# A change to a kernel

A Trainium2 kernel in raw Bass. Each change is traced through the code before it is run; then its result is given, and at the end why.

## The inputs

From the reference program:

~~~python
kernel_name = 'mk_adaln_ffn_d1_seqx_r4_2280d0'
~~~

The reference program's inputs, by name, type and shape:

~~~text
x: float32 [64, 64, 512]
cond_2048: float32 [64, 512]
L0_cond_coupling: float32 [512, 512]
L0_cond_bias: float32 [512]
L0_ffn_gate_w: float32 [8, 512]
L0_ffn_gate_bias: float32 [8]
L0_ffn_shared_gw: float32 [1408, 512]
L0_ffn_shared_dw: float32 [512, 704]
L0_ffn_up_w: float32 [8, 704, 512]
L0_ffn_down_w: float32 [8, 512, 352]
~~~

## The kernel

This version passes the check below. Parts that the changes do not touch are left out, as marked.

~~~python
from contextlib import ExitStack
import numpy as np
import concourse.bass as bass
from concourse import mybir
F32 = mybir.dt.float32
F16 = mybir.dt.float16
I32 = mybir.dt.int32
ACT = mybir.ActivationFunctionType
ALU = mybir.AluOpType
AXIS = mybir.AxisListType
P = 128
B, T, N = 64, 64, 512
NC = N // P
E = 8
H = 352
TOKENS = B * T
TILES = TOKENS // P
STEPS = P // B
STAGES = 4
GS = STEPS * STAGES
UP = NC * 2 * H
HK = [(k, min(P, H - k)) for k in range(0, H, P)]
WC = UP + len(HK) * N
DT, EPS, ALPHA, BETA, CLAMP = 0.01, 0.08, 0.7, 0.8, 20.0
STEP = [DT / 2, DT / 2, DT, DT / 6]
SW = 2.0 ** 8
SX = 2.0 ** 11
ST = 2.0 ** 15
SH = 2.0 ** 4
ROW = N + 1 + E
IOW = 16 * -(-ROW // 16)
REGION = TOKENS + P
NO_ROWS = E * REGION
TAGS = 4
SLOTS = (TOKENS * 2 + E * (P - 1)) // P + 1
GROUPS = (2,) * 16
FIRST_OF = [sum(GROUPS[:g]) for g in range(len(GROUPS) + 1)]
GM = max(GROUPS)
assert FIRST_OF[-1] == TILES
def full_tiles(tiles):
    return -(-(2 * P * tiles - E * (P - 1)) // P)
def group_of(tile):
    return sum(first <= tile for first in FIRST_OF[1:])
def listed_groups(n):
    return sum(first < n - 1 for first in FIRST_OF[1:])
PIECES = [(c, min(N, UP - c), P) for c in range(0, UP, N)] + [(UP + k * N, N, HK[k][1]) for k in range(len(HK))]
PT = 2 * len(PIECES)
FIRST = NC + 1
WTILES = (E + 2) // 2
STG = 3
PIECES_OF = (3,2,2,2,2,3,2,2)
PIECES_AT = [range(sum(PIECES_OF[:i]), sum(PIECES_OF[:i + 1])) for i in range(GS)]
BY_POOL = [n in [at[-1] for at in PIECES_AT] for n in range(PT)]
assert PT % STG == 0
SPLIT_LATE = (0, 5, 6)
ROUTE_FIRST = [((), (), (), (), ()),
               ((0,), (1,), (2,), (3,), (4,)),
               ((5,), (6,), (7,), (8,), (9,)),
# ... lines 59 to 63 left out
ROUTE_SECOND = [((), (), (), (25,), (26,)),
# ... lines 65 to 71 left out
ROUTE_LAST = [((), (), (), (), ()),
# ... lines 73 to 79 left out
NROUTE, ENTER = 44, 33
def route_of(tile):
    if tile == TILES:
        return len(GROUPS) - 1, ROUTE_LAST
    if tile in FIRST_OF[1:]:
        return group_of(tile - 1), ROUTE_FIRST
    if tile - 1 in FIRST_OF[1:]:
        return group_of(tile - 2), ROUTE_SECOND
    return None
X_AT, X0 = [], [0]
for n in range(TILES + 1):
    ready = full_tiles(FIRST_OF[listed_groups(n)])
    X_AT.append(2 if n > WTILES and ready >= X0[n] + (3 if n == TILES else 2) else 0)
    X0.append(X0[n] + X_AT[n])
XTILE = X_AT.index(2)
assert all(X_AT[XTILE:])
XFIRST = X0[TILES + 1]
JOBS0 = [0, 0]
JOB_OF = []
# ... lines 99 to 103 left out
    def __init__(self, tile, jobs=None, xjobs=None):
        self.tile = tile
        self.jobs0 = JOBS0[tile] if jobs is None else jobs
        self.x0 = X0[tile] if xjobs is None else xjobs
    def tiles(self, per, off=0, local=0):
        return per * (self.tile + off) + local
    def jobs(self, j):
        return self.jobs0 + j
    def xjobs(self, x, per=1, local=0):
        return per * (self.x0 + x) + local
ENDING = Pos(TILES)
def tail_pos(it):
    return Pos(TILES + 1, JOBS0[TILES + 1] + 2 * it, XFIRST + 2 * it)
NTAIL = (SLOTS - XFIRST) // 2
assert SLOTS % 2 == 0
def build(nc, drive, cond, rows, coupling, bias, gate, gate_bias, up, down, out, xs):
    with ExitStack() as ctx:
        def sb(name, shape, dt=F32):
            return ctx.enter_context(nc.sbuf_tensor(name, shape, dt))
        def pb(name, shape, dt=F32):
            return ctx.enter_context(nc.psum_tensor(name, shape, dt))
        w = sb("w", [P, E + 2, 2, WC], F16)
        cw = sb("cw", [P, 2, NC, N], F16)
        gw = sb("gw", [P, 2, NC, E], F16)
        gb = sb("gb", [P, E])
# ... lines 129 to 137 left out
        qp = sb("qp", [P, 2, NC, P], F16)
        hid = sb("hid", [P, H])
        ht = sb("ht", [P, 2, len(HK), P], F16)
        io = sb("io", [P, 2, GM, IOW])
        res = sb("res", [P, N])
        x_t = [sb(f"x_t{i}", [P, 2 * NC, P], F16) for i in range(2)]
        y = [sb(f"y{i}", [P, N]) for i in range(2)]
        ident = sb("ident", [P, P])
        upper = sb("upper", [P, P], F16)
        ones = sb("ones", [P, P], F16)
# ... lines 148 to 150 left out
        fresh, upto, first_at, away, here = (sb(k, [P, E]) for k in "fresh upto first_at away here".split())
        unit = sb("unit", [P, E])
        steps_of = sb("steps_of", [P, GM])
        best, which, part = (sb(k, [P, GM]) for k in "best which part".split())
# ... lines 155 to 158 left out
        cols = sb("cols", [P, 6 + TAGS])
# ... lines 160 to 174 left out
        tanh, cube = tanh_bank[:, 0], tanh_bank[:, 1]
        RANK, TOTAL, LIST = 0, GM * E, GM * E + E
        names = ("blank cond_in consts_in consts set_up zeroed bias_rdy "
                 "w_in0 w_in1 w_in2 w_in3 w_in4 w_hi w_lo w_scaled w_lo_pool "
                 "tanh_rdy th_rdy tl_rdy sq_rdy rk_mm cubic_rdy base_rdy next_raw q_rdy "
                 "v_rdy w_rdy p_rdy p0_rdy half_base ref_rdy ref2_rdy z_rdy third_rdy drv_in0 drv_in1 d_rdy "
                 "qsum psum1 psum3 psum3a psum4 qh_rdy qp_rdy "
                 "up_mm sg_rdy h_rdy ht_mm hth_rdy hts_rdy y_mm lg_mm sc_rdy route "
                 "chosen_rdy rank_mm idx_rdy list_rdy list_mm todo_rdy "
                 "rows_rdy tags_rdy sending sent10 sent11 sent20 sent21 stored res_in res_rdy "
                 "x_t_in0 x_t_in1 tag_in0 tag_in1 tag_in2 tag_in3 y_rdy y_free fill_rdy fill_in filled_up").split()
        s = {n: ctx.enter_context(nc.semaphore(n)) for n in names}
        stage_buf = [x_t[0][:].rearrange("p a c -> p (a c)").bitcast(F32), y[0][:],
                     x_t[1][:].rearrange("p a c -> p (a c)").bitcast(F32)]
        def all_sent(eng, groups):
            for odd in range(2):
                tiles = sum(GROUPS[odd:groups:2])
                if tiles:
                    eng.wait_ge(s[f"sent1{odd}"], 16 * tiles)
                    eng.wait_ge(s[f"sent2{odd}"], 16 * tiles)
        def p_ready(eng, pos, i):
            k, st = i % STAGES, i // STAGES
            if k == 0:
                eng.wait_ge(s["p0_rdy"], pos.tiles(STEPS, 0, st + 1))
            else:
                eng.wait_ge(s["p_rdy"], pos.tiles(3 * STEPS, 0, 3 * st + k))
        def piece(pos, n):
            which, (c, cols, pp) = n // len(PIECES), PIECES[n % len(PIECES)]
            e = which + (2 * (pos.tile - 1) if pos.tile else E)
            h0 = HK[(c - UP) // N][0] if c >= UP else 0
            src = up[e, :, c:c + cols] if c < UP else down[e, h0:h0 + pp, :]
            return src, pp, cols, w[0:pp, e, 0, c:c + cols], w[0:pp, e, 1, c:c + cols]
        def split_wait(eng, pos, n):
            if n < 0 and pos.tile == 0:
                eng.wait_ge(s["w_lo"], STG + n + 1)
                return
            off, n = (0, n) if n >= 0 else (-1, n + PT)
            upto = sum(BY_POOL[m] == BY_POOL[n] for m in range(n + 1))
            if BY_POOL[n]:
                eng.wait_ge(s["w_lo_pool"], pos.tiles(sum(BY_POOL), off, upto))
            else:
                eng.wait_ge(s["w_lo"], pos.tiles(PT - sum(BY_POOL), off, FIRST + upto))
        def all_split(eng, tiles):
            eng.wait_ge(s["w_lo"], FIRST + tiles * (PT - sum(BY_POOL)) if tiles else NC)
            if tiles:
                eng.wait_ge(s["w_lo_pool"], tiles * sum(BY_POOL))
        def piece_load(eng, pos, n):
            src, pp, cols, _, _ = piece(pos, n)
            b = n % STG
            split_wait(eng, pos, n - STG)
            eng.dma_start(stage_buf[b][0:pp, 0:cols], src).then_inc(s[f"w_in{b}"], 16)
        def piece_hi(eng, pos, n):
            _, pp, cols, hi, _ = piece(pos, n)
            b = n % STG
            eng.wait_ge(s[f"w_in{b}"], pos.tiles(PT // STG * 16, 0, 16 * (n // STG + 2)))
            eng.activation(hi, stage_buf[b][0:pp, 0:cols], ACT.Copy, scale=SW).then_inc(s["w_hi"], 1)
            if BY_POOL[n]:
                eng.activation(stage_buf[b][0:pp, 0:cols], stage_buf[b][0:pp, 0:cols], ACT.Copy,
                               scale=SW).then_inc(s["w_scaled"], 1)
        def piece_lo(eng, pos, n):
            _, pp, cols, hi, lo = piece(pos, n)
            b = n % STG
            if BY_POOL[n]:
                eng.wait_ge(s["w_scaled"], pos.tiles(sum(BY_POOL), 0, sum(BY_POOL[:n + 1])))
                eng.tensor_tensor(lo, stage_buf[b][0:pp, 0:cols], hi, ALU.subtract).then_inc(s["w_lo_pool"], 1)
                return
            eng.wait_ge(s["w_hi"], pos.tiles(PT, 0, FIRST + n + 1))
            eng.scalar_tensor_tensor(lo, stage_buf[b][0:pp, 0:cols], SW, hi, ALU.mult,
                                     ALU.subtract).then_inc(s["w_lo"], 1)
        first_buf = stage_buf + [qp[:].rearrange("p a b c -> p (a b c)").bitcast(F32), hid[:]]
        first_pieces = [(coupling[:, k, :], N, cw[:, 0, k, :], cw[:, 1, k, :]) for k in range(NC)]
        first_pieces.append((gate, NC * E, gw[:, 0].rearrange("p a b -> p (a b)"), gw[:, 1].rearrange("p a b -> p (a b)")))
        block = ctx.enter_context(nc.Block())
        @block.sync
        def _(sp):
            sp.dma_start(q[0][:], cond).then_inc(s["cond_in"], 16)
            for n, (src, cols, _, _) in enumerate(first_pieces):
                sp.dma_start(first_buf[n][:, 0:cols], src).then_inc(s[f"w_in{n}"], 16)
            sp.dma_start(bias_sb[:], bias).then_inc(s["consts_in"], 16)
            sp.dma_start(gb[:], gate_bias.rearrange("(a n) -> a n", a=1).to_broadcast([P, E])).then_inc(s["consts_in"], 16)
            for t in range(STEPS):
                sp.dma_start(drv[t][:], drive[t]).then_inc(s[f"drv_in{t}"], 16)
            sp.wait_ge(s["zeroed"], 1)
            sp.dma_start(out[TOKENS:TOKENS + P, :], res[:]).then_inc(s["blank"], 16)
            sp.wait_ge(s["set_up"], 1)
            sp.dma_start(xs[NO_ROWS:NO_ROWS + P, :], io[:, 0, 0, 0:ROW]).then_inc(s["stored"], 16)
            def drive_in(pos, st):
                t = pos.tiles(STEPS, 0, st + STEPS)
                sp.wait_ge(s["qsum"], pos.tiles(3 * STEPS, 0, 3 * st + 2))
                sp.dma_start(drv[st][:], drive[t]).then_inc(s[f"drv_in{st}"], 16)
            def expert_rows_in(pos, x, row):
                slot = pos.xjobs(x)
                if slot >= 2:
                    sp.wait_ge(s["up_mm"], JOB_OF[slot - 2] + 1)
                sp.dma_start_transpose(x_t[slot % 2][:], xs[bass.ds(row, P), 0:N].bitcast(F16)).then_inc(
                    s[f"x_t_in{slot % 2}"], 16)
# ... lines 271 to 279 left out
            def rows_of_state(pos):
                g = group_of(pos.tile - 1)
                j = pos.tile - 1 - FIRST_OF[g]
                sp.wait_ge(s["qp_rdy"], pos.tiles(STEPS))
                if g >= 2 and j == 0:
                    sp.wait_ge(s[f"sent1{g % 2}"], 16 * sum(GROUPS[g % 2:g:2]))
                    sp.wait_ge(s[f"sent2{g % 2}"], 16 * sum(GROUPS[g % 2:g:2]))
                sp.dma_start_transpose(io[:, g % 2, j, 0:N].bitcast(F16).rearrange("p (c n) -> p c n", n=P),
                                       qp[:].rearrange("p a k t -> p (a k t)")).then_inc(s["rows_rdy"], 16)
# ... lines 289 to 294 left out
            def rows_of(pos, x0, x1):
                return listed(pos, x0, x1, 0, NO_ROWS)
            def experts_of(pos, x0, x1):
                return listed(pos, x0, x1, SLOTS, E - 1)
            def residual_in(pos):
                r0 = pos.tiles(P, -1)
                sp.wait_ge(s["stored"], pos.tiles(16))
                sp.dma_start(res[:], rows[r0:r0 + P, :]).then_inc(s["res_in"], 16)
            def result_out(pos):
                r0 = pos.tiles(P, -1)
                sp.wait_ge(s["res_rdy"], pos.tiles(1))
                sp.dma_start(out[r0:r0 + P, :], res[:]).then_inc(s["stored"], 16)
            def tile_part(pos, chain, weights, ffn, experts, last=False):
                if ffn:
                    rows_of_state(pos)
                if experts:
                    listed_now = listed_groups(pos.tile)
                    sp.wait_ge(s["todo_rdy"], listed_now)
                    row = rows_of(pos, 0, 3 if last else 2)
                    all_sent(sp, listed_now)
                    expert_rows_in(pos, 0, row[0])
                    e = experts_of(pos, 0, 3 if last else 2)
                for i in range(GS):
                    if weights:
                        for n in PIECES_AT[i]:
                            piece_load(sp, pos, n)
                    if ffn and i == 1:
                        residual_in(pos)
                    if chain and i == 3:
                        drive_in(pos, 0)
                    if experts and i == 3:
                        expert_rows_in(pos, 1, row[1])
                        expert_tags_in(pos, 0, row[0], e[0])
                    if ffn and i == 6:
                        result_out(pos)
                    if chain and i == 7:
                        drive_in(pos, 1)
                    if experts and i == 7:
                        expert_tags_in(pos, 1, row[1], e[1])
                    if last and i == 6:
                        all_sent(sp, len(GROUPS))
                        sp.dma_start(io[:, 0, 0, 0:ROW], xs[NO_ROWS:NO_ROWS + P, :]).then_inc(s["fill_in"], 16)
                    if last and i == 7:
                        expert_rows_in(pos, 2, row[2])
                return (row[2], e[2]) if last else None
            for n in range(TILES):
                if n == 1:
                    sp.wait_ge(s["blank"], 16)
                if n == XTILE:
                    all_split(sp, WTILES)
                tile_part(Pos(n), n < TILES - 1, n < WTILES, n > 0, X_AT[n] > 0)
            third_job = tile_part(ENDING, False, False, True, True, True)
            sp.wait_ge(s["todo_rdy"], len(GROUPS))
            pos = tail_pos(0)
            expert_rows_in(pos, 1, rows_of(pos, 1, 2)[1])
            expert_tags_in(pos, 0, *third_job)
            sp.wait_ge(s["filled_up"], 16 * E)
            sp.wait_ge(s["todo_rdy"], len(GROUPS) + 1)
            for it in range(1, NTAIL):
                pos = tail_pos(it)
# ... lines 355 to 364 left out
        def _(pool):
# ... lines 366 to 393 left out
            def stage(pos, i):
                k, st = i % STAGES, i // STAGES
                g, t = pos.tiles(GS, 0, i), pos.tiles(STEPS, 0, st)
                pool.wait_ge(s["q_rdy"], g + 1)
                if k == 0:
                    pool.wait_ge(s["d_rdy"], t + 1)
                    tt(ref[:], q[0][:], drv[st][:], ALU.add).then_inc(s["ref_rdy"], 1)
                p_ready(pool, pos, i)
                tt(vel[:], q[k][:], p[k][:], ALU.subtract).then_inc(s["v_rdy"], 1)
                if k == 2:
                    pool.wait_ge(s["psum1"], t + 1)
                    pool.wait_ge(s["base_rdy"], g + 1)
                if k == 3:
                    tt(p[1][:], p[1][:], p[3][:], ALU.add).then_inc(s["psum3a"], 1)
                    pool.wait_ge(s["psum3a"], t + 1)
                    tt(p[1][:], p[1][:], p[0][:], ALU.subtract).then_inc(s["psum3"], 1)
                else:
                    pool.wait_ge(s["w_rdy"], g + 1)
                    tt(p[k + 1][:], p[0][:], vel[:], ALU.add).then_inc(s["p_rdy"], 1)
                if k == 1:
                    pool.wait_ge(s["half_base"], g + 1)
                    pool.wait_ge(s["ref_rdy"], t + 1)
                    tt(ref[:], ref[:], drv[st][:], ALU.add).then_inc(s["ref2_rdy"], 1)
                    tt(drv[st][:], drv[st][:], q[0][:], ALU.subtract).then_inc(s["z_rdy"], 1)
# ... lines 418 to 426 left out
            def fill_up(experts):
                for e in experts:
                    pool.indirect_dma_start(
                        out=xs[:, :], out_offset=bass.IndirectOffsetOnAxis(ap=fill_idx[:, e:e + 1], axis=0),
                        in_=io[:, 0, 0, 0:ROW], in_offset=None).then_inc(s["filled_up"], 16)
            def add_result(pos, x):
                if pos.x0 + x > 0:
                    pool.wait_ge(s["y_free"], pos.xjobs(x, 16, 0))
                pool.wait_ge(s["y_rdy"], pos.xjobs(x, 1, 1))
                pool.sem_inc(s["sending"], 1)
                pool.indirect_dma_start(
                    out=out[:, :], out_offset=bass.IndirectOffsetOnAxis(ap=tok[pos.xjobs(x) % TAGS][:, 0:1], axis=0),
                    in_=y[pos.xjobs(x) % 2][:], in_offset=None, compute_op=ALU.add).then_inc(s["y_free"], 16)
            def tile_part(pos, chain, weights, before):
                for i in range(GS):
                    if chain:
                        stage(pos, i)
                    if weights:
                        for n in [n for n in PIECES_AT[i] if BY_POOL[n]]:
                            piece_lo(pool, pos, n)
                    if before and i == 0:
                        pool.wait_ge(s["stored"], pos.tiles(16))
                        add_result(pos, -2)
                    if before and i == 2:
                        add_result(pos, -1)
                    if chain and pos.tile - 1 in FIRST_OF[1:] and i in (2, 4):
                        send_rows(group_of(pos.tile - 2), i // 2 - 1)
                    if not chain and i in (5, 6):
                        send_rows(len(GROUPS) - 1, i - 5)
                    if not chain and i == 7:
                        pool.wait_ge(s["fill_in"], 16)
                        pool.wait_ge(s["fill_rdy"], 1)
                        fill_up(range(E // 2))
            for n in range(TILES + 1):
                tile_part(Pos(n), n < TILES, n < WTILES, n > 0 and X_AT[n - 1] > 0)
            pos = tail_pos(0)
            pool.wait_ge(s["stored"], 16 * (TILES + 1))
            add_result(pos, -2)
            fill_up(range(E // 2, E))
# ... lines 466 to 472 left out
        def _(act):
            def tanh_of(pos, i):
                g = pos.tiles(GS, 0, i)
                src = q[i % STAGES]
                act.wait_ge(s["q_rdy"], g + 1)
                act.activation(tanh, src[:], ACT.Tanh).then_inc(s["tanh_rdy"], 1)
                act.wait_ge(s["tanh_rdy"], g + 1)
                act.activation(th[:, 0], tanh, ACT.Copy, scale=ST).then_inc(s["th_rdy"], 1)
                act.activation(cube, src[:], ACT.Square, scale=3.0 ** -0.5).then_inc(s["sq_rdy"], 1)
            def velocity(pos, i):
                g, k = pos.tiles(GS, 0, i), i % STAGES
                act.wait_ge(s["v_rdy"], g + 1)
                act.activation(vel[:], vel[:], ACT.Copy, scale=STEP[k] * EPS * BETA).then_inc(s["w_rdy"], 1)
            def third(pos, st):
                act.wait_ge(s["z_rdy"], pos.tiles(STEPS, 0, st + 1))
                act.activation(drv[st][:], drv[st][:], ACT.Copy, scale=1.0 / 3.0).then_inc(s["third_rdy"], 1)
# ... lines 489 to 492 left out
            def gate_of(pos, j):
                act.wait_ge(s["up_mm"], pos.jobs(j) + 1)
                act.activation(hid[:], ps_g[:, 0:H], ACT.Silu, scale=1.0 / (SW * SX)).then_inc(s["sg_rdy"], 1)
            def hidden_lead(pos, j):
                act.wait_ge(s["ht_mm"], pos.jobs(j) + 1)
                act.activation(ht[:, 0], ps_t[:], ACT.Copy).then_inc(s["hth_rdy"], 1)
            def scores(pos):
                g = group_of(pos.tile - 1)
                m = GROUPS[g] * E
                act.wait_ge(s["lg_mm"], pos.tiles(1))
                act.activation(r["z"][:, 0:m], ps_l[:, 0:m], ACT.Copy, scale=1.0 / (SW * SX))
                act.activation(r["zt"][:, 0:m], ps_l[:, 0:m], ACT.Silu, scale=1.0 / (SW * SX))
                act.activation(r["sc"][:, 0:m], ps_l[:, 0:m], ACT.Tanh, scale=0.5 / (SW * SX)).then_inc(s["sc_rdy"], 1)
            def weighted(pos, x, j):
                act.wait_ge(s["y_mm"], pos.jobs(j) + 1)
                slot = pos.xjobs(x)
                act.wait_ge(s[f"tag_in{slot % TAGS}"], 32 * (slot // TAGS + 1))
                if slot >= 2:
                    act.wait_ge(s["y_free"], 16 * (slot - 1))
                act.activation(y[slot % 2][:], ps_y[:], ACT.Identity, scale=ws[slot % TAGS]).then_inc(s["y_rdy"], 1)
            def tile_part(pos, chain, weights, ffn, experts, before):
                for i in range(GS):
                    if chain and i % STAGES:
                        velocity(pos, i)
                    if before and i == 0:
                        hidden_lead(pos, -1)
                    if ffn and i in (1, 3):
                        gate_of(pos, i // 2)
                    if experts and i in (5, 7):
                        gate_of(pos, i // 2)
                    if ffn and i in (2, 4):
                        hidden_lead(pos, i // 2 - 1)
                    if experts and i == 6:
                        hidden_lead(pos, 2)
                    if chain and i % STAGES == 0:
                        velocity(pos, i)
                    if weights:
                        for n in PIECES_AT[i]:
                            piece_hi(act, pos, n)
                    if chain:
                        tanh_of(pos, i + 1)
                        if i % STAGES == 1:
                            third(pos, i // STAGES)
                        if i % STAGES == STAGES - 1:
                            st = i // STAGES
                            if ffn and st == 0:
                                act.wait_ge(s["rows_rdy"], pos.tiles(16))
                            act.activation(qp[:, 0, :, st * B:(st + 1) * B], q[0][:], ACT.Copy,
                                           scale=SX).then_inc(s["qh_rdy"], 1)
                    if pos.tile in FIRST_OF[1:] and i == 0:
                        scores(pos)
                    if before and i == 1:
                        weighted(pos, -1, -1)
                    if experts and i == 7:
                        weighted(pos, 0, 2)
# ... lines 548 to 552 left out
            for n in range(TILES + 1):
                if n == 1:
                    act.wait_ge(s["stored"], 16)
                tile_part(Pos(n), n < TILES, n < WTILES, n > 0, X_AT[n] > 0, n > 0 and X_AT[n - 1] > 0)
            pos = tail_pos(0)
            hidden_lead(pos, -1)
            for it in range(NTAIL):
# ... lines 560 to 562 left out
        def _(dve):
# ... lines 564 to 576 left out
            def next_tile(pos):
                return Pos(pos.tile + 1)
            def drive_of(pos, st):
                dve.wait_ge(s[f"drv_in{st}"], pos.tiles(16, 0, 16))
                stt(drv[st][:], drv[st][:], DT / 2, bias_sb[:].rearrange("p (c o) -> p c o", o=1).to_broadcast([P, NC, B]),
                    ALU.mult, ALU.add).then_inc(s["d_rdy"], 1)
# ... lines 583 to 641 left out
            def tanh_rest(pos, i):
                dve.wait_ge(s["sq_rdy"], pos.tiles(GS, 0, i + 2))
                stt(th[:, 1], tanh, ST, th[:, 0], ALU.mult, ALU.subtract).then_inc(s["tl_rdy"], 1)
            def state_rest(pos, st, off=0):
                cols = slice(st * B, (st + 1) * B)
                dve.wait_ge(s["qh_rdy"], pos.tiles(STEPS, off, st + 1))
                stt(qp[:, 1, :, cols], q[0][:], SX, qp[:, 0, :, cols], ALU.mult, ALU.subtract).then_inc(s["qp_rdy"], 1)
# ... lines 649 to 657 left out
                def by_tile(t):
                    return t.rearrange("p (a e) -> p a e", e=E)
                def of_token(t):
                    return t[:, 0:m].rearrange("p (a o) -> p a o", o=1).to_broadcast([P, m, E])
                def of_expert(t):
                    return t[:].rearrange("p (o e) -> p o e", o=1).to_broadcast([P, m, E])
# ... lines 664 to 759 left out
            def list_out(nth):
                dve.wait_ge(s["list_mm"], nth)
                dve.tensor_copy(todo[:], ps_n[0:1, LIST:LIST + 2 * SLOTS]).then_inc(s["todo_rdy"], 1)
            def hidden(pos, j):
                dve.wait_ge(s["sg_rdy"], pos.jobs(j) + 1)
                stt(hid[:], ps_u[:, 0:H], SH / (SW * SX), hid[:], ALU.mult, ALU.mult).then_inc(s["h_rdy"], 1)
            def hidden_rest(pos, j):
                dve.wait_ge(s["hth_rdy"], pos.jobs(j) + 1)
                tt(ht[:, 1], ps_t[:], ht[:, 0], ALU.subtract).then_inc(s["hts_rdy"], 1)
            def shared_out(pos):
                dve.wait_ge(s["y_mm"], pos.jobs(1) + 1)
                dve.wait_ge(s["res_in"], pos.tiles(16))
                stt(res[:], ps_y[:], 1.0 / (SW * SH), res[:], ALU.mult, ALU.add).then_inc(s["res_rdy"], 1)
            def tile_part(pos, chain, weights, ffn, experts, before, more):
                g, table = route_of(pos.tile) or (0, ROUTE_LAST)
                routed = route_of(pos.tile) is not None
                for i in range(GS):
                    if chain:
                        base_of(pos, i, ffn)
                    else:
                        if i == 0:
                            end_of_tile(pos)
                        for at in table[i][:2]:
                            routing(g, at)
                    if chain and i == STAGES:
                        state_rest(pos, 0)
                    if ffn and i == 3 or experts and i == 7:
                        hidden(pos, i // 2)
                    if routed:
                        routing(g, table[i][2])
                    if weights:
                        for n in [n for n in PIECES_AT[i] if not BY_POOL[n]][:-1 if i in SPLIT_LATE else None]:
                            piece_lo(dve, pos, n)
                    if ffn and i == 6:
                        shared_out(pos)
                    if chain:
                        next_state(pos, i)
                    if routed:
                        routing(g, table[i][3])
                    if chain:
                        sums(pos, i)
                        if i == 0:
                            drive_of(pos, 1)
                        if i == STAGES and more:
                            drive_of(next_tile(pos), 0)
                    if ffn and i == 1 or experts and i == 5:
                        hidden(pos, i // 2)
                    if weights and i in SPLIT_LATE:
                        piece_lo(dve, pos, [n for n in PIECES_AT[i] if not BY_POOL[n]][-1])
                    if before and i == 0:
                        hidden_rest(pos, -1)
                    if ffn and i in (2, 4):
                        hidden_rest(pos, i // 2 - 1)
                    if experts and i == 6:
                        hidden_rest(pos, 2)
                    if chain:
                        tanh_rest(pos, i)
                    if routed:
                        routing(g, table[i][4])
                    if not chain and i == 5:
                        dve.tensor_scalar(fill_idx[:], count[:], slots_of, None, ALU.add).then_inc(s["fill_rdy"], 1)
# ... lines 821 to 829 left out
            for n in range(TILES + 1):
                if n == 1:
                    dve.wait_ge(s["stored"], 16)
                tile_part(Pos(n), n < TILES, n < WTILES, n > 0, X_AT[n] > 0,
                          n > 0 and X_AT[n - 1] > 0, n < TILES - 1)
            list_out(len(GROUPS))
            pos = tail_pos(0)
            hidden_rest(pos, -1)
            dve.wait_ge(s["todo_rdy"], len(GROUPS))
            dve.tensor_scalar(fresh[:], rem[:], 0.5, None, ALU.is_ge).then_inc(s["route"], 1)
            routing(len(GROUPS), range(ENTER, NROUTE), ENTER - 1)
            tail_part(pos, True)
# ... lines 842 to 844 left out
        def _(pe):
# ... lines 846 to 859 left out
            PAIRS = ((0, 0), (0, 1), (1, 0))
# ... lines 861 to 875 left out
            def turn_of(pos, j):
                pe.wait_ge(s["h_rdy"], pos.jobs(j) + 1)
                for k, (h0, hn) in enumerate(HK):
                    last = pe.transpose(ps_t[0:hn, k], hid[:, h0:h0 + hn], ident[:])
                last.then_inc(s["ht_mm"], 1)
            def down_of(pos, j, weights, first=True, final=True):
                pe.wait_ge(s["hts_rdy"], pos.jobs(j) + 1)
                for k, (_, hn) in enumerate(HK):
                    for a, b in PAIRS:
                        last = mm(ps_y[:], ht[0:hn, a, k], weights(hn, b, UP + k * N, N),
                                  start=first and k == 0 and a == b, stop=final and k == len(HK) - 1 and a == 1)
                last.then_inc(s["y_mm"], 1)
            def shared(a):
                return lambda pp, b, c, n: w[0:pp, E + a, b, c:c + n]
            def expert(e):
                return lambda pp, b, c, n: w[0:pp, bass.ds(e, 1), b, c:c + n].rearrange("p o c -> p (o c)")
            def expert_up(pos, x, j, e):
                slot = pos.xjobs(x)
                pe.wait_ge(s[f"x_t_in{slot % 2}"], 16 * (slot // 2 + 1))
                up_of(pos, j, x_t[slot % 2][:].rearrange("p (a b) c -> p a b c", a=2), expert(e))
            def ranks(g):
                m = GROUPS[g]
                pe.wait_ge(s["tags_rdy"], g + 1)
                for back in range(m):
                    mm(ps_n[:, RANK + back * E:RANK + m * E], (ones if back else upper)[:], chosen[:, 0:(m - back) * E],
# ... lines 901 to 910 left out
            def experts_of(pos, x0, x1=2):
                at, n = pos.xjobs(x0, 1, SLOTS), x1 - x0
                _, found = nc.values_load_multi_w_load_instructions(
                    todo[0:1, at:at + n],
                    engines=[mybir.EngineType.PE], min_val=0, max_val=E - 1)
                return dict(zip(range(x0, x1), found))
            def tile_part(pos, chain, ffn, experts, before, last=False):
                for i in range(GS):
                    if chain:
                        chain_of(pos, i)
                    if ffn and i == 0:
                        if listed_groups(pos.tile):
                            pe.wait_ge(s["todo_rdy"], listed_groups(pos.tile))
                        router(pos)
                        up_of(pos, 0, qp, shared(0))
                        if experts:
                            e = experts_of(pos, -1 if before else 0, 3 if last else 2)
                    if ffn and i == 1:
                        if before:
                            pe.wait_ge(s["y_rdy"], pos.xjobs(-1))
                            down_of(pos, -1, expert(e[-1]))
                        turn_of(pos, 0)
                    if ffn and i == 2:
                        up_of(pos, 1, qp, shared(1))
                    if ffn and i == 3:
                        if before:
                            pe.wait_ge(s["y_rdy"], pos.xjobs(0))
                        down_of(pos, 0, shared(0), final=False)
                        turn_of(pos, 1)
                    if last and i == 3:
                        ranks(group_of(pos.tile - 1))
                    if experts and i == 4:
                        expert_up(pos, 0, 2, e[0])
                    if ffn and i == 5:
                        down_of(pos, 1, shared(1), first=False)
                    if experts and i == 5:
                        turn_of(pos, 2)
                    if experts and i == 6:
                        expert_up(pos, 1, 3, e[1])
                    if experts and i == 7:
                        pe.wait_ge(s["res_rdy"], pos.tiles(1))
                        down_of(pos, 2, expert(e[0]))
                        turn_of(pos, 3)
                    if chain and i == 6 and pos.tile - 1 in FIRST_OF[1:]:
                        list_row(group_of(pos.tile - 2) + 1)
                    if chain and i == 7 and pos.tile in FIRST_OF[1:]:
                        ranks(group_of(pos.tile - 1))
                    if last and i == 7:
                        list_row(group_of(pos.tile - 1) + 1)
                return e if last else None
            def tail_part(pos, e):
                for x in range(2):
                    expert_up(pos, x, x, e[x])
                    pe.wait_ge(s["y_rdy"], pos.xjobs(x - 1))
                    down_of(pos, x - 1, expert(e[x - 1]))
                    turn_of(pos, x)
            pe.wait_ge(s["set_up"], 1)
            for n in range(TILES):
                if n in (0, 1, XTILE):
                    all_split(pe, min(n, WTILES))
                tile_part(Pos(n), True, n > 0, X_AT[n] > 0, n > 0 and X_AT[n - 1] > 0)
            e = tile_part(ENDING, False, True, True, True, True)
            pos = tail_pos(0)
            e = {x - 2: number for x, number in e.items()}
            expert_up(pos, 0, 0, e[0])
            pe.wait_ge(s["todo_rdy"], len(GROUPS))
            e.update(experts_of(pos, 1))
            pe.wait_ge(s["y_rdy"], pos.xjobs(-1))
            down_of(pos, -1, expert(e[-1]))
            turn_of(pos, 0)
# ... lines 981 to 993 left out
def kernel(x, cond_2048, L0_cond_coupling, L0_cond_bias, L0_ffn_gate_w, L0_ffn_gate_bias, L0_ffn_shared_gw,
# ... lines 995 to 997 left out
    def split(a, n):
        return np.ascontiguousarray(a.reshape(n, P, -1).transpose(1, 0, 2))
# ... lines 1000 to 1005 left out
        half = slice(i * H, (i + 1) * H)
# ... lines 1007 to 1020 left out
    aps = [nc.dram_tensor(n, a.shape, F32, kind="ExternalInput").ap() for n, a in arrays.items()]
    out = nc.dram_tensor("result", (TOKENS + P, N), F32, kind="ExternalOutput").ap()
    xs = nc.dram_tensor("expert_rows", (NO_ROWS + P, ROW), F32, kind="Internal").ap()
# ... lines 1024 to 1027 left out
~~~

## The check

Each version is built for the chip and then run in the instruction-level simulator with its race detector on. The run must end, and the outputs must be finite and agree with the reference within bounds. A version can fail by a data race, a semaphore race, a deadlock, NaN or inf, wrong values, a read of memory that it has not written, or a refusal by the build. The simulator fills memory that was never written with NaN and refuses most reads of bytes that still belong to an earlier tile.

## Change 1, to the kernel above

~~~diff
--- before.py
+++ after.py
@@ -43,16 +43,25 @@
     return sum(first <= tile for first in FIRST_OF[1:])
 def listed_groups(n):
     return sum(first < n - 1 for first in FIRST_OF[1:])
-PIECES = [(c, min(N, UP - c), P) for c in range(0, UP, N)] + [(UP + k * N, N, HK[k][1]) for k in range(len(HK))]
-PT = 2 * len(PIECES)
 FIRST = NC + 1
-WTILES = (E + 2) // 2
-STG = 3
-PIECES_OF = (3,2,2,2,2,3,2,2)
-PIECES_AT = [range(sum(PIECES_OF[:i]), sum(PIECES_OF[:i + 1])) for i in range(GS)]
-BY_POOL = [n in [at[-1] for at in PIECES_AT] for n in range(PT)]
-assert PT % STG == 0
-SPLIT_LATE = (0, 5, 6)
+PIECES = [(2 * H, P)] * NC + [(N, hn) for _, hn in HK]
+PIECE_AT = [2 * sum(cols for cols, _ in PIECES[:n]) for n in range(len(PIECES))]
+W16 = 2 * WC
+AHEAD = 3 * 2 * N
+PER = len(PIECES)
+NP = (E + 2) * PER
+BY_POOL = [n % PER >= (NC if n < 2 * PER else PER // 2) for n in range(NP)]
+HI_AT = {}
+for n in range(NP):
+    g = (2, 2, 3, 3, 4, 4, 4, 5, 5, 5, 6, 6, 6, 7, 7, 7)[n] if n < 16 else GS + n - 16
+    HI_AT.setdefault(g, []).append(n)
+LO_AT = {g + (g >= GS): at for g, at in HI_AT.items()}
+LOAD_AT = {}
+for e in range(E):
+    g = max(1, PER * e - 3)
+    LOAD_AT[g] = (e, True)
+    LOAD_AT[g + 2] = (e, False)
+XFIRST_TILE = max(LO_AT) // GS + 1
 ROUTE_FIRST = [((), (), (), (), ()),
                ((0,), (1,), (2,), (3,), (4,)),
                ((5,), (6,), (7,), (8,), (9,)),
@@ -89,7 +98,7 @@
 X_AT, X0 = [], [0]
 for n in range(TILES + 1):
     ready = full_tiles(FIRST_OF[listed_groups(n)])
-    X_AT.append(2 if n > WTILES and ready >= X0[n] + (3 if n == TILES else 2) else 0)
+    X_AT.append(2 if n >= XFIRST_TILE and ready >= X0[n] + (3 if n == TILES else 2) else 0)
     X0.append(X0[n] + X_AT[n])
 XTILE = X_AT.index(2)
 assert all(X_AT[XTILE:])
@@ -122,7 +131,9 @@
             return ctx.enter_context(nc.sbuf_tensor(name, shape, dt))
         def pb(name, shape, dt=F32):
             return ctx.enter_context(nc.psum_tensor(name, shape, dt))
-        w = sb("w", [P, E + 2, 2, WC], F16)
+        arena = sb("arena", [P, (E + 2) * W16 + AHEAD], F16)
+        w = arena[:, 0:(E + 2) * W16].rearrange("p (e c) -> p e c", c=W16)
+        late = [arena[:, (E + 2) * W16 + i * 2 * N:(E + 2) * W16 + (i + 1) * 2 * N] for i in range(3)]
         cw = sb("cw", [P, 2, NC, N], F16)
         gw = sb("gw", [P, 2, NC, E], F16)
         gb = sb("gb", [P, E])
@@ -140,8 +151,8 @@
         ht = sb("ht", [P, 2, len(HK), P], F16)
         io = sb("io", [P, 2, GM, IOW])
         res = sb("res", [P, N])
-        x_t = [sb(f"x_t{i}", [P, 2 * NC, P], F16) for i in range(2)]
-        y = [sb(f"y{i}", [P, N]) for i in range(2)]
+        x_t = [late[i].rearrange("p (c t) -> p c t", t=P) for i in range(2)]
+        y = [late[2].bitcast(F32), sb("y1", [P, N])]
         ident = sb("ident", [P, P])
         upper = sb("upper", [P, P], F16)
         ones = sb("ones", [P, P], F16)
@@ -175,6 +186,8 @@
         tanh, cube = tanh_bank[:, 0], tanh_bank[:, 1]
         RANK, TOTAL, LIST = 0, GM * E, GM * E + E
         names = ("blank cond_in consts_in consts set_up zeroed bias_rdy "
+                 "w_up0 w_up1 w_up2 w_up3 w_up4 w_up5 w_up6 w_up7 w_up8 w_up9 "
+                 "w_down0 w_down1 w_down2 w_down3 w_down4 w_down5 w_down6 w_down7 w_down8 w_down9 "
                  "w_in0 w_in1 w_in2 w_in3 w_in4 w_hi w_lo w_scaled w_lo_pool "
                  "tanh_rdy th_rdy tl_rdy sq_rdy rk_mm cubic_rdy base_rdy next_raw q_rdy "
                  "v_rdy w_rdy p_rdy p0_rdy half_base ref_rdy ref2_rdy z_rdy third_rdy drv_in0 drv_in1 d_rdy "
@@ -184,8 +197,7 @@
                  "rows_rdy tags_rdy sending sent10 sent11 sent20 sent21 stored res_in res_rdy "
                  "x_t_in0 x_t_in1 tag_in0 tag_in1 tag_in2 tag_in3 y_rdy y_free fill_rdy fill_in filled_up").split()
         s = {n: ctx.enter_context(nc.semaphore(n)) for n in names}
-        stage_buf = [x_t[0][:].rearrange("p a c -> p (a c)").bitcast(F32), y[0][:],
-                     x_t[1][:].rearrange("p a c -> p (a c)").bitcast(F32)]
+        first_buf = [half.bitcast(F32) for half in late]
         def all_sent(eng, groups):
             for odd in range(2):
                 tiles = sum(GROUPS[odd:groups:2])
@@ -198,50 +210,46 @@
                 eng.wait_ge(s["p0_rdy"], pos.tiles(STEPS, 0, st + 1))
             else:
                 eng.wait_ge(s["p_rdy"], pos.tiles(3 * STEPS, 0, 3 * st + k))
-        def piece(pos, n):
-            which, (c, cols, pp) = n // len(PIECES), PIECES[n % len(PIECES)]
-            e = which + (2 * (pos.tile - 1) if pos.tile else E)
-            h0 = HK[(c - UP) // N][0] if c >= UP else 0
-            src = up[e, :, c:c + cols] if c < UP else down[e, h0:h0 + pp, :]
-            return src, pp, cols, w[0:pp, e, 0, c:c + cols], w[0:pp, e, 1, c:c + cols]
-        def split_wait(eng, pos, n):
-            if n < 0 and pos.tile == 0:
-                eng.wait_ge(s["w_lo"], STG + n + 1)
+        def piece(n):
+            e, k = divmod(n, PER)
+            cols, pp = PIECES[k]
+            at = e * W16 + PIECE_AT[k]
+            raw = arena[0:pp, at + AHEAD:at + AHEAD + 2 * cols].bitcast(F32)
+            return raw, arena[0:pp, at:at + cols], arena[0:pp, at + cols:at + 2 * cols]
+        def up_load(eng, e):
+            at = e * W16 + AHEAD
+            eng.dma_start(arena[:, at:at + 2 * UP].bitcast(F32), up[e - 2 if e >= 2 else E + e]).then_inc(s[f"w_up{e}"], 16)
+        def down_load(eng, e):
+            if e == E + 1:
+                eng.wait_ge(s["w_lo"], FIRST)
+            for k, (h0, hn) in enumerate(HK):
+                eng.dma_start(piece(e * PER + NC + k)[0], down[e - 2 if e >= 2 else E + e, h0:h0 + hn, :]).then_inc(
+                    s[f"w_down{e}"], 16)
+        def split_until(eng, n):
+            eng.wait_ge(s["w_lo"], FIRST + n - sum(BY_POOL[:n]))
+            if sum(BY_POOL[:n]):
+                eng.wait_ge(s["w_lo_pool"], sum(BY_POOL[:n]))
+        def piece_hi(eng, n):
+            raw, hi, _ = piece(n)
+            e, k = divmod(n, PER)
+            if k == 0:
+                eng.wait_ge(s[f"w_up{e}"], 16)
+            if k == NC:
+                eng.wait_ge(s[f"w_down{e}"], 16 * len(HK))
+            split_until(eng, max(n - 1, 0))
+            eng.activation(hi, raw, ACT.Copy, scale=SW).then_inc(s["w_hi"], 1)
+        def piece_scaled(eng, n):
+            raw, _, _ = piece(n)
+            eng.activation(raw, raw, ACT.Copy, scale=SW).then_inc(s["w_scaled"], 1)
+        def piece_lo(eng, n):
+            raw, hi, lo = piece(n)
+            if BY_POOL[n]:
+                eng.wait_ge(s["w_scaled"], sum(BY_POOL[:n + 1]))
+                eng.tensor_tensor(lo, raw, hi, ALU.subtract).then_inc(s["w_lo_pool"], 1)
                 return
-            off, n = (0, n) if n >= 0 else (-1, n + PT)
-            upto = sum(BY_POOL[m] == BY_POOL[n] for m in range(n + 1))
-            if BY_POOL[n]:
-                eng.wait_ge(s["w_lo_pool"], pos.tiles(sum(BY_POOL), off, upto))
-            else:
-                eng.wait_ge(s["w_lo"], pos.tiles(PT - sum(BY_POOL), off, FIRST + upto))
-        def all_split(eng, tiles):
-            eng.wait_ge(s["w_lo"], FIRST + tiles * (PT - sum(BY_POOL)) if tiles else NC)
-            if tiles:
-                eng.wait_ge(s["w_lo_pool"], tiles * sum(BY_POOL))
-        def piece_load(eng, pos, n):
-            src, pp, cols, _, _ = piece(pos, n)
-            b = n % STG
-            split_wait(eng, pos, n - STG)
-            eng.dma_start(stage_buf[b][0:pp, 0:cols], src).then_inc(s[f"w_in{b}"], 16)
-        def piece_hi(eng, pos, n):
-            _, pp, cols, hi, _ = piece(pos, n)
-            b = n % STG
-            eng.wait_ge(s[f"w_in{b}"], pos.tiles(PT // STG * 16, 0, 16 * (n // STG + 2)))
-            eng.activation(hi, stage_buf[b][0:pp, 0:cols], ACT.Copy, scale=SW).then_inc(s["w_hi"], 1)
-            if BY_POOL[n]:
-                eng.activation(stage_buf[b][0:pp, 0:cols], stage_buf[b][0:pp, 0:cols], ACT.Copy,
-                               scale=SW).then_inc(s["w_scaled"], 1)
-        def piece_lo(eng, pos, n):
-            _, pp, cols, hi, lo = piece(pos, n)
-            b = n % STG
-            if BY_POOL[n]:
-                eng.wait_ge(s["w_scaled"], pos.tiles(sum(BY_POOL), 0, sum(BY_POOL[:n + 1])))
-                eng.tensor_tensor(lo, stage_buf[b][0:pp, 0:cols], hi, ALU.subtract).then_inc(s["w_lo_pool"], 1)
-                return
-            eng.wait_ge(s["w_hi"], pos.tiles(PT, 0, FIRST + n + 1))
-            eng.scalar_tensor_tensor(lo, stage_buf[b][0:pp, 0:cols], SW, hi, ALU.mult,
-                                     ALU.subtract).then_inc(s["w_lo"], 1)
-        first_buf = stage_buf + [qp[:].rearrange("p a b c -> p (a b c)").bitcast(F32), hid[:]]
+            eng.wait_ge(s["w_hi"], FIRST + n + 1)
+            eng.scalar_tensor_tensor(lo, raw, SW, hi, ALU.mult, ALU.subtract).then_inc(s["w_lo"], 1)
+        first_buf = first_buf + [qp[:].rearrange("p a b c -> p (a b c)").bitcast(F32), hid[:]]
         first_pieces = [(coupling[:, k, :], N, cw[:, 0, k, :], cw[:, 1, k, :]) for k in range(NC)]
         first_pieces.append((gate, NC * E, gw[:, 0].rearrange("p a b -> p (a b)"), gw[:, 1].rearrange("p a b -> p (a b)")))
         block = ctx.enter_context(nc.Block())
@@ -254,6 +262,9 @@
             sp.dma_start(gb[:], gate_bias.rearrange("(a n) -> a n", a=1).to_broadcast([P, E])).then_inc(s["consts_in"], 16)
             for t in range(STEPS):
                 sp.dma_start(drv[t][:], drive[t]).then_inc(s[f"drv_in{t}"], 16)
+            for e in range(2):
+                up_load(sp, e)
+                down_load(sp, e)
             sp.wait_ge(s["zeroed"], 1)
             sp.dma_start(out[TOKENS:TOKENS + P, :], res[:]).then_inc(s["blank"], 16)
             sp.wait_ge(s["set_up"], 1)
@@ -304,7 +315,7 @@
                 r0 = pos.tiles(P, -1)
                 sp.wait_ge(s["res_rdy"], pos.tiles(1))
                 sp.dma_start(out[r0:r0 + P, :], res[:]).then_inc(s["stored"], 16)
-            def tile_part(pos, chain, weights, ffn, experts, last=False):
+            def tile_part(pos, chain, ffn, experts, last=False):
                 if ffn:
                     rows_of_state(pos)
                 if experts:
@@ -315,9 +326,9 @@
                     expert_rows_in(pos, 0, row[0])
                     e = experts_of(pos, 0, 3 if last else 2)
                 for i in range(GS):
-                    if weights:
-                        for n in PIECES_AT[i]:
-                            piece_load(sp, pos, n)
+                    if pos.tiles(GS, 0, i) in LOAD_AT:
+                        e, is_up = LOAD_AT[pos.tiles(GS, 0, i)]
+                        (up_load if is_up else down_load)(sp, e + 2)
                     if ffn and i == 1:
                         residual_in(pos)
                     if chain and i == 3:
@@ -341,9 +352,9 @@
                 if n == 1:
                     sp.wait_ge(s["blank"], 16)
                 if n == XTILE:
-                    all_split(sp, WTILES)
-                tile_part(Pos(n), n < TILES - 1, n < WTILES, n > 0, X_AT[n] > 0)
-            third_job = tile_part(ENDING, False, False, True, True, True)
+                    split_until(sp, NP)
+                tile_part(Pos(n), n < TILES - 1, n > 0, X_AT[n] > 0)
+            third_job = tile_part(ENDING, False, True, True, True)
             sp.wait_ge(s["todo_rdy"], len(GROUPS))
             pos = tail_pos(0)
             expert_rows_in(pos, 1, rows_of(pos, 1, 2)[1])
@@ -437,13 +448,13 @@
                 pool.indirect_dma_start(
                     out=out[:, :], out_offset=bass.IndirectOffsetOnAxis(ap=tok[pos.xjobs(x) % TAGS][:, 0:1], axis=0),
                     in_=y[pos.xjobs(x) % 2][:], in_offset=None, compute_op=ALU.add).then_inc(s["y_free"], 16)
-            def tile_part(pos, chain, weights, before):
+            def tile_part(pos, chain, before):
                 for i in range(GS):
                     if chain:
                         stage(pos, i)
-                    if weights:
-                        for n in [n for n in PIECES_AT[i] if BY_POOL[n]]:
-                            piece_lo(pool, pos, n)
+                    for n in LO_AT.get(pos.tiles(GS, 0, i), ()):
+                        if BY_POOL[n]:
+                            piece_lo(pool, n)
                     if before and i == 0:
                         pool.wait_ge(s["stored"], pos.tiles(16))
                         add_result(pos, -2)
@@ -458,7 +469,7 @@
                         pool.wait_ge(s["fill_rdy"], 1)
                         fill_up(range(E // 2))
             for n in range(TILES + 1):
-                tile_part(Pos(n), n < TILES, n < WTILES, n > 0 and X_AT[n - 1] > 0)
+                tile_part(Pos(n), n < TILES, n > 0 and X_AT[n - 1] > 0)
             pos = tail_pos(0)
             pool.wait_ge(s["stored"], 16 * (TILES + 1))
             add_result(pos, -2)
@@ -510,7 +521,7 @@
                 if slot >= 2:
                     act.wait_ge(s["y_free"], 16 * (slot - 1))
                 act.activation(y[slot % 2][:], ps_y[:], ACT.Identity, scale=ws[slot % TAGS]).then_inc(s["y_rdy"], 1)
-            def tile_part(pos, chain, weights, ffn, experts, before):
+            def tile_part(pos, chain, ffn, experts, before):
                 for i in range(GS):
                     if chain and i % STAGES:
                         velocity(pos, i)
@@ -526,11 +537,15 @@
                         hidden_lead(pos, 2)
                     if chain and i % STAGES == 0:
                         velocity(pos, i)
-                    if weights:
-                        for n in PIECES_AT[i]:
-                            piece_hi(act, pos, n)
+                    for n in HI_AT.get(pos.tiles(GS, 0, i), ()):
+                        piece_hi(act, n)
+                        if pos.tile == 0 and BY_POOL[n]:
+                            piece_scaled(act, n)
                     if chain:
                         tanh_of(pos, i + 1)
+                        for n in HI_AT.get(pos.tiles(GS, 0, i), ()):
+                            if pos.tile > 0 and BY_POOL[n]:
+                                piece_scaled(act, n)
                         if i % STAGES == 1:
                             third(pos, i // STAGES)
                         if i % STAGES == STAGES - 1:
@@ -553,7 +568,7 @@
             for n in range(TILES + 1):
                 if n == 1:
                     act.wait_ge(s["stored"], 16)
-                tile_part(Pos(n), n < TILES, n < WTILES, n > 0, X_AT[n] > 0, n > 0 and X_AT[n - 1] > 0)
+                tile_part(Pos(n), n < TILES, n > 0, X_AT[n] > 0, n > 0 and X_AT[n - 1] > 0)
             pos = tail_pos(0)
             hidden_lead(pos, -1)
             for it in range(NTAIL):
@@ -770,7 +785,7 @@
                 dve.wait_ge(s["y_mm"], pos.jobs(1) + 1)
                 dve.wait_ge(s["res_in"], pos.tiles(16))
                 stt(res[:], ps_y[:], 1.0 / (SW * SH), res[:], ALU.mult, ALU.add).then_inc(s["res_rdy"], 1)
-            def tile_part(pos, chain, weights, ffn, experts, before, more):
+            def tile_part(pos, chain, ffn, experts, before, more):
                 g, table = route_of(pos.tile) or (0, ROUTE_LAST)
                 routed = route_of(pos.tile) is not None
                 for i in range(GS):
@@ -787,9 +802,6 @@
                         hidden(pos, i // 2)
                     if routed:
                         routing(g, table[i][2])
-                    if weights:
-                        for n in [n for n in PIECES_AT[i] if not BY_POOL[n]][:-1 if i in SPLIT_LATE else None]:
-                            piece_lo(dve, pos, n)
                     if ffn and i == 6:
                         shared_out(pos)
                     if chain:
@@ -804,8 +816,10 @@
                             drive_of(next_tile(pos), 0)
                     if ffn and i == 1 or experts and i == 5:
                         hidden(pos, i // 2)
-                    if weights and i in SPLIT_LATE:
-                        piece_lo(dve, pos, [n for n in PIECES_AT[i] if not BY_POOL[n]][-1])
+                    if pos.tile > 0:
+                        for n in LO_AT.get(pos.tiles(GS, 0, i), ()):
+                            if not BY_POOL[n]:
+                                piece_lo(dve, n)
                     if before and i == 0:
                         hidden_rest(pos, -1)
                     if ffn and i in (2, 4):
@@ -830,7 +844,7 @@
             for n in range(TILES + 1):
                 if n == 1:
                     dve.wait_ge(s["stored"], 16)
-                tile_part(Pos(n), n < TILES, n < WTILES, n > 0, X_AT[n] > 0,
+                tile_part(Pos(n), n < TILES, n > 0, X_AT[n] > 0,
                           n > 0 and X_AT[n - 1] > 0, n < TILES - 1)
             list_out(len(GROUPS))
             pos = tail_pos(0)
@@ -885,10 +899,15 @@
                         last = mm(ps_y[:], ht[0:hn, a, k], weights(hn, b, UP + k * N, N),
                                   start=first and k == 0 and a == b, stop=final and k == len(HK) - 1 and a == 1)
                 last.then_inc(s["y_mm"], 1)
+            def w_at(b, c):
+                if c < UP:
+                    k, at = divmod(c, 2 * H)
+                    return PIECE_AT[k] + b * 2 * H + at
+                return PIECE_AT[NC + (c - UP) // N] + b * N
             def shared(a):
-                return lambda pp, b, c, n: w[0:pp, E + a, b, c:c + n]
+                return lambda pp, b, c, n: w[0:pp, a, w_at(b, c):w_at(b, c) + n]
             def expert(e):
-                return lambda pp, b, c, n: w[0:pp, bass.ds(e, 1), b, c:c + n].rearrange("p o c -> p (o c)")
+                return lambda pp, b, c, n: w[0:pp, 2:][0:pp, bass.ds(e, 1), w_at(b, c):w_at(b, c) + n].rearrange("p o c -> p (o c)")
             def expert_up(pos, x, j, e):
                 slot = pos.xjobs(x)
                 pe.wait_ge(s[f"x_t_in{slot % 2}"], 16 * (slot // 2 + 1))
@@ -966,8 +985,12 @@
                     turn_of(pos, x)
             pe.wait_ge(s["set_up"], 1)
             for n in range(TILES):
-                if n in (0, 1, XTILE):
-                    all_split(pe, min(n, WTILES))
+                if n == 0:
+                    pe.wait_ge(s["w_lo"], NC)
+                if n == 1:
+                    split_until(pe, 2 * PER)
+                if n == XTILE:
+                    split_until(pe, NP)
                 tile_part(Pos(n), True, n > 0, X_AT[n] > 0, n > 0 and X_AT[n - 1] > 0)
             e = tile_part(ENDING, False, True, True, True, True)
             pos = tail_pos(0)
~~~

### Trace

1. The hunks in order.
   - Constants: `PIECES` becomes 4 of (704, 128) plus (512,128), (512,128), (512,96). `PER`=7 and `NP`=70. The new tables are `PIECE_AT`, `HI_AT`, `LO_AT` and `LOAD_AT`; `BY_POOL` is redefined.
   - `X_AT` now uses `XFIRST_TILE`.
   - `w`, `x_t` and `y[0]` become views of one `arena`. `late` is its last 3072 f16 elements.
   - Semaphores: 20 names `w_up*`, `w_down*` are added.
   - `stage_buf` goes; `first_buf` takes the three `late` parts, `qp` and `hid`.
   - The helpers `piece`, `up_load`, `down_load`, `split_until`, `piece_hi`, `piece_scaled` and `piece_lo` are rewritten without `pos`.
   - Sync loads shared experts 0 and 1 early, the others by `LOAD_AT`. At `XTILE` it waits with `split_until(sp, NP)`.
   - Pool splits by `LO_AT`. Act leads by `HI_AT`, with `piece_scaled` after `tanh_of` in later tiles.
   - DVE loses both old `piece_lo` blocks and gains one, under `if pos.tile > 0:`.
   - PE gets `w_at`, new `shared`/`expert` views, and three `split_until`-style waits.

2. Space. `WC` = 2816 + 1536 = 4352, so `W16` = 8704. The arena is 87040 + 3072 = 90112 f16, or 180224 bytes. The old `w` took 174080 bytes, and two `x_t` and `y0` took 2048 each, 180224 together. There is no growth. The names total stays below the 256 on the core, of which some are reserved.

3. Does a load land on live bytes? `up_load(e)` writes elements 3072 to 8704 of expert e's own region. `down_load(e)` writes 8704 to 11776, the first 3072 of region e+1. These ranges are disjoint over all e, and no hi or lo is written in region e before its own raw arrives. For e = 9 the down raw is `late`, used earlier by the first pieces; `eng.wait_ge(s["w_lo"], FIRST)` covers that.

4. Does a hi write overrun an unread raw? Piece k has offset 0, 1408, 2816, 4224, 5632, 6656, 7680, with raw 3072 further on.
   - Piece 2 writes 2816 to 4224 and meets raw 0 (3072 to 4480), so piece 0 must be split.
   - Piece 4 writes 5632 to 6656 and meets raws 1 and 2.
   - Piece 7 writes 8704 to 10112 and meets raws 4 and 5.
   - Piece 8 writes 10112 to 11520 and meets raws 5 and 6.
   
   The youngest raw met is always n-2. `split_until(eng, max(n - 1, 0))` demands pieces 0 to n-2, which is exactly sufficient. So that wait is essential, and its increments must come.

5. Who increments for tile 0? `HI_AT` puts pieces 0,1 at g=2; 2,3 at g=3; 4,5,6 at g=4; 7,8,9 at 5; 10,11,12 at 6; 13,14,15 at 7; piece 16 at g=8, up to 69 at g=61. `LO_AT` leaves g below 8 unchanged and moves the rest one later: 16 at g=9, 69 at g=62. `BY_POOL` is true for k = 4, 5, 6 when n < 14. So pieces 0 to 3, 7 to 10, and also 14 and 15 belong to DVE, all in slots 2 to 7, which are tile 0.

6. Does DVE run them? The new block is `if pos.tile > 0:` then `for n in LO_AT.get(pos.tiles(GS, 0, i), ()):`. In tile 0 it is skipped. In tile 1 the keys are 8 to 15; key 8 is absent and key 9 gives piece 16. Pieces 0 to 3 therefore have no DVE call there at all.

7. Could another DVE line split them? Both old calls, `piece_lo(dve, pos, n)` and the `SPLIT_LATE` one, are removed. The omitted parts (`base_of`, `next_state`, `sums` and others) are unchanged by the diff. `piece_lo` changed from `(eng, pos, n)` to `(eng, n)`, so an unchanged call that suited the old form would not fit the new one. The hunk offsets on DVE also run on without a gap: +15 at lines 770 and 787, +12 at 804 after three removals, +14 at 830. No added call is concealed. Pool takes only pieces where `BY_POOL[n]` holds. So the tile 0 pieces of DVE have no splitter.

8. Run Act in tile 0.
   - i=2, n=0: waits `w_up0` ≥ 16, then `split_until(0)`, `w_lo` ≥ 5. `FIRST` = 5 matches the first pieces, so this passes. n=1 also asks for 5.
   - i=3, n=2: `split_until(1)` waits `w_lo` ≥ 5 + 1 - 0 = 6. The sixth increment is piece 0's `piece_lo`, on DVE, which step 7 found to be missing.
   
   Act stops there, before `tanh_of(pos, 4)`.

9. Can DVE go on to a later tile and raise `w_lo` some other way? In tile 0 at i=3 `tanh_rest` waits `sq_rdy` ≥ 0 + 3 + 2 = 5. Act has raised it for stages 0 (the lead-in, which the count i + 2 implies) to 3, four times; the fifth is in `tanh_of(pos, 4)` behind the blocked wait. DVE therefore holds no later than that. Pool also stalls: `q_rdy` of following stages depends on the chain, and its `w_scaled` for piece 4 never comes. PE would stop at tile 1 on `split_until(pe, 2 * PER)`, needing `w_lo` ≥ 5 + 14 - 6 = 13. Nothing breaks the circle.

10. Remaining places, briefly.
    - `LOAD_AT` keys 1, 3, 4, 6, 11, 13 up to 46, 48 do not collide, and expert 9's load at 46 comes before its lead at g=55.
    - `w_at` agrees with `piece`: hi at `PIECE_AT[k]`, lo a width later (704 or 512). The calls in `up_of` are left out, so whether a slice crosses a 704 boundary is not shown.
    - Shared experts are now indices 0 and 1, loaded from `up[E + e]`; `expert` views start at 2. These agree.
    - `x_t` and `y[0]` over `late` are first used from `XTILE`, behind `split_until(sp, NP)`.
    - Act scaling before the Pool subtraction is kept by `w_scaled`.

11. Weighing. The layout and the overwrite distances hold. The one fault is certain on every schedule: the DVE part of the split for tile 0 is not issued, and Act's wait for `w_lo` ≥ 6 in the first tile cannot be met. It halts the recurrence before any output exists, and before a shared weight is used. The forecast is a hang, found as a deadlock.

Verdict before the run: it deadlocks (chance of passing: 3 in 100).

### Result

The version deadlocked.

~~~text
DeadlockException: Deadlock detected!
simulate(): machine quiescent with 53 timeline(s) still parked — deadlock:
  core 0 I-16704: parked on SemWait { wait: SyncWait { sync_type: semaphore, id: 137, ant_name: Some("th_rdy"), wait_mode: sem_ge_imm, wait_value: Some(5), wait_reg: None }, receive_overhead_ns: 29 }
  core 0 I-16721: 
~~~

## Trying a fix

Step 8 already found this fault. The message's `th_rdy` at 5 needs the fifth `tanh_of`, `tanh_of(pos, 4)`, which Act cannot reach past its `w_lo` ≥ 6. The parked engine is likely PE. The repair supplies DVE's tile 0 splits where the removed block stood.

~~~diff
--- before.py
+++ after.py
@@ -803,4 +803,8 @@
                     if routed:
                         routing(g, table[i][2])
+                    if pos.tile == 0:
+                        for n in LO_AT.get(pos.tiles(GS, 0, i), ()):
+                            if not BY_POOL[n]:
+                                piece_lo(dve, n)
                     if ffn and i == 6:
                         shared_out(pos)
~~~

DVE now issues pieces 0 to 3, 7 to 10, 14 and 15 in tile 0, before `next_state`. Piece 9's lead needs piece 7 split within the same stage, before Act's `third`; this early place avoids waiting in `sums` first. Piece 15 needs Pool's piece 13 after `stage(pos, 7)`, whose printed waits look satisfied. The space is unchanged. What remains is a fault behind the hang, in omitted `base_of` or `up_of`, or in the new views. Chance of passing: 88 in 100.

The patched version passed the check.

The run confirms that issuing the ten tile 0 splits on DVE ends the deadlock; the patched version was not run on a chip. The patch cures the fault, adds no wait beyond those of `piece_lo`, and gives up no part of the change. The forecast's point that the early place avoids a wait in `sums` rests on left-out lines. Dropping `if pos.tile > 0:` instead is another place to mend, untested.

## Why change 1 failed

The deciding rule comes from the code: a `wait_ge` passes only if some issued instruction brings the semaphore to its value. Before the change, both DVE blocks of `piece_lo` stood under `weights`, which is true in tile 0, so each piece led there was also split. A chip would hang too without the missing increments: any increment of `w_lo` beyond the first five would have to come from DVE's later tiles, and DVE cannot reach those while Act is stopped.

The trace in hindsight. The forecast of a deadlock was right. Steps 6 and 8 decided it.

Step 4 is false in "The youngest raw met is always n-2" and "exactly sufficient": piece 6 writes 7680 to 8704 and meets only raw 3 (7296 to 8704), which is n-3, while raw 4 begins at 8704. The wait is still enough.

Step 9 takes the lead-in `tanh_of` from left-out lines, and PE's stop "at tile 1" leans on the left-out `chain_of`; PE likely parks earlier, on `th_rdy`. No second fault showed. The pass of the patched version settles step 10's doubt about slices across 704, for the simulator only.

To carry over. When work moves from a per-tile block into a schedule table shared by several engines, list for each engine every table entry its guarded loop reaches in the first tile, and match each consumer's semaphore waits there, not only its first, to increments that are really issued and that do not themselves depend on the wait having passed.
